# A change to a kernel

A Trainium2 kernel in raw Bass. Each change is traced through the code before it is run; then its result is given, and at the end why.

## The inputs

From the reference program:

~~~python
kernel_name = 'mk_decoder_preln_d1_seqx_r4_61b5e3'
~~~

The reference program's inputs, by name, type and shape:

~~~text
x: float32 [16, 256, 256]
ctx_1024: float32 [16, 256, 256]
L0_attn_Wk: float32 [256, 256]
L0_attn_bk: float32 [256]
L0_attn_Wv: float32 [256, 256]
L0_attn_bv: float32 [256]
L0_attn_Wq: float32 [256, 256]
L0_attn_bq: float32 [256]
L0_xattn_Wq: float32 [256, 1024]
L0_xattn_bq: float32 [1024]
L0_xattn_Wk: float32 [256, 1024]
L0_xattn_bk: float32 [1024]
L0_xattn_Wv: float32 [256, 1024]
L0_xattn_bv: float32 [1024]
L0_xattn_Wo: float32 [1024, 256]
L0_xattn_bo: float32 [256]
L0_ffn_W_up: float32 [64, 1024]
L0_ffn_A_up: float32 [64, 64, 32]
L0_ffn_B_up: float32 [64, 64, 32]
L0_ffn_scale_up: float32 [1]
L0_ffn_bias_up: float32 [4096]
L0_ffn_W_down: float32 [64, 4096]
L0_ffn_A_down: float32 [64, 32, 64]
L0_ffn_B_down: float32 [64, 32, 64]
L0_ffn_scale_down: float32 [1]
L0_ffn_bias_down: float32 [1024]
~~~

## The kernel

This version passes the check below. Parts that the changes do not touch are left out, as marked.

~~~python
import math
from contextlib import ExitStack
import numpy as np
import concourse.bass as bass
from concourse import mybir
F32 = mybir.dt.float32
I32 = mybir.dt.int32
U32 = mybir.dt.uint32
ALU = mybir.AluOpType
ACT = mybir.ActivationFunctionType
P = 128
BATCH, SEQ, DIM = 16, 256, 256
RT = SEQ // P
CT = DIM // P
HEADS, KEY = 16, 64
PAIRS = HEADS // 2
EXPERTS, TOPK = 64, 2
TOKENS = SEQ * DIM // 1024
D1, F1 = 32, 64
UP_TOK = P // D1
UP_GROUPS = TOKENS // UP_TOK
DN_TOK = 8
DN_GROUPS = TOKENS // DN_TOK
UP_SLOTS, DN_SLOTS = 4, 3
GROUPS = UP_GROUPS + DN_GROUPS
CHOOSERS = {"pool": {"up": range(0, 2), "dn": range(0, 0)},
            "dve": {"up": range(2, 5), "dn": range(0, 8)},
            "act": {"up": range(5, 8), "dn": range(8, 16)}}
LOADED = 4
CHOOSE_PARTS = 2
LN_EPS = 1e-5
BIG = 1.0e9
TOP = 3.0e38
def at(b, per_batch, k):
    return b * per_batch + k
def hold(eng, passed, sem, value):
    eng.wait_ge(sem, value)
    eng.sem_inc(passed, 1)
def spread(ap, axis, n):
    wide = ap.unsqueeze(axis)
    shape = list(wide.shape)
    shape[axis] = n
    return wide.to_broadcast(shape)
def decoder_layer(nc, t, out):
    ctx = ExitStack()
    with ctx:
        def sb(name, shape, dt=F32):
            return ctx.enter_context(nc.sbuf_tensor(name, shape, dt))
        def sem(name):
            return ctx.enter_context(nc.semaphore(name))
# ... lines 51 to 74 left out
        x = sb("x", [P, RT, DIM])
        x1 = sb("x1", [P, RT, DIM])
        x2 = sb("x2", [P, RT, DIM])
        ctxT = sb("ctxT", [P, CT, SEQ])
# ... lines 79 to 92 left out
        pair = [shared[:, 4, i * 256:(i + 1) * 256].rearrange("p (t d) -> p t d", t=RT) for i in (0, 1)]
        fpower = sb("fpower", [P, RT])
        fnorm = sb("fnorm", [P, RT])
        fscale = sb("fscale", [P, RT])
# ... lines 97 to 103 left out
        pre = [pre_both[i * F1:(i + 1) * F1, :] for i in (0, 1)]
        own = sb("own", [P, TOKENS * D1])
        A_UP, B_UP = TOPK * UP_TOK * F1, TOPK * F1
        A_DN, B_DN = DN_TOK * TOPK * D1, DN_TOK // 2 * TOPK * D1
        chosen_up = [sb(f"chosen_up{i}", [P, A_UP + B_UP]) for i in range(UP_SLOTS)]
        chosen_dn = [sb(f"chosen_dn{i}", [P, A_DN + B_DN]) for i in range(DN_SLOTS)]
        yT = sb("yT", [P, CT, SEQ])
        W = [sb(f"W{i}", [P, A_DN // 2]) for i in (0, 1)]
        top_val = sb("top_val", [F1, 8])
        top_idx = sb("top_idx", [F1, 8], U32)
        gap = sb("gap", [F1, 1])
        egap = sb("egap", [F1, 1])
        den = sb("den", [F1, 1])
        prob = sb("prob", [F1, TOPK])
        place = sb("place", [F1, TOPK])
        route_diag = sb("route_diag", [F1, 2 * TOKENS * TOPK])
        pm = sb("pm", [P, TOKENS])
        offsets = sb("offsets", [1, TOKENS * TOPK], I32)
        wnat = h[:, 0:1536].rearrange("p (i j c) -> p i j c", i=3, j=2)
        dft = h[:, 1536:2048].rearrange("p (j f) -> p j f", j=2)
        bv_wide = h[:, 2048:3072].rearrange("p (m n) -> p m n", m=PAIRS)
        bnat = h[:, 3072:3078].rearrange("p (j i) -> p j i", j=2)
        bo_row = h[0:1, 3328:3584]
        def bank(name):
            return ctx.enter_context(nc.psum_tensor(name, [P, 512], F32))
        TR, S0, S1, PT, O, FA, FB, G = (bank(n) for n in ("TR", "S0", "S1", "PT", "O", "FA", "FB", "G"))
        S, F, X = [S0, S1], [FA, FB], [O, TR]
        k_banks = v_banks = [S0, S1, PT, O]
        q_banks = [PT, O, FA, FB]
        fourier_tables, key_tables, attn_tables, ffn_tables = (
            sem("fourier_tables"), sem("key_tables"), sem("attn_tables"), sem("ffn_tables"))
        folded, folded_kept, bv_spread, bias_made, vals_ones, exponents = (
            sem("folded"), sem("folded_kept"), sem("bv_spread"), sem("bias_made"), sem("vals_ones"), sem("exponents"))
        x_loaded, ctx_loaded, out_stored = sem("x_loaded"), sem("ctx_loaded"), sem("out_stored")
        ln_stats = [sem(f"ln{i}_stats") for i in (1, 2, 3)]
        ln_moments = [sem(f"ln{i}_moments") for i in (1, 2, 3)]
        ln_rstd = [sem(f"ln{i}_rstd") for i in (1, 2, 3)]
        ln_done = [sem(f"ln{i}_done") for i in (1, 2, 3)]
        xn_turned, xnT_ready = sem("xn_turned"), sem("xnT_ready")
        proj_done = sem("proj_done")
        proj_kept = sem("proj_kept")
        straight, crossed, lane_fixed = sem("straight"), sem("crossed"), sem("lane_fixed")
        summed, Q_ready, Qsq_ready = sem("summed"), sem("Q_ready"), sem("Qsq_ready")
        inverse_done, fpower_kept = sem("inverse_done"), sem("fpower_kept")
        fnorm_step, fscale_ready = sem("fnorm_step"), sem("fscale_ready")
        x1_done, x1_biased, x2_done = sem("x1_done"), sem("x1_biased"), sem("x2_done")
# ... lines 150 to 155 left out
        chosen_act, chosen_dve, chosen_pool = sem("chosen_act"), sem("chosen_dve"), sem("chosen_pool")
        zeroed, x2_biased = sem("zeroed"), sem("x2_biased")
        logits_done, top_found, gap_exp = sem("logits_done"), sem("top_found"), sem("gap_exp")
        gap_ready, route_step, route_ready = sem("gap_ready"), sem("route_step"), sem("route_ready")
        route_spread, pm_ready, offsets_ready = sem("route_spread"), sem("pm_ready"), sem("offsets_ready")
        first_done, W_ready, second_done = sem("first_done"), sem("W_ready"), sem("second_done")
        hidden_in, h_ready, y_kept = sem("hidden_in"), sem("h_ready"), sem("y_kept")
        y_turned, out_ready = sem("y_turned"), sem("out_ready")
        result_free = sem("result_free")
        passed = sem("passed")
        FOURIER_LOADS = 6
        KEY_LOADS = 6
        ATTN_LOADS = 4
        FFN_LOADS = 9
        block = ctx.enter_context(nc.Block())
        def own_parts(n, il):
            dst = own[n * D1:(n + 1) * D1, :].rearrange("j (g n r c i) -> j n i c g r", n=UP_TOK, r=4, c=CT, i=4)
            src = xn3T[il * D1:(il + 1) * D1, :, :].rearrange("j c (g n r) -> j n c g r", n=UP_TOK, r=4)
            return dst[:, n, il], src[:, n]
        def share_of(name, layer):
            units = CHOOSERS[name][layer]
            return units, units.start * (UP_GROUPS if layer == "up" else DN_GROUPS)
        def fetch_offsets(held, kind, n, name):
            layer, g, step = ("up", n, 2 * F1) if n < UP_GROUPS else ("dn", n - UP_GROUPS, 2 * D1)
            if g % LOADED:
                return
            units, first = share_of(name, layer)
            first += g * len(units)
            values = nc.values_load_multi_w_load_instructions(
                offsets[0:1, first:first + LOADED * len(units)], engines=[kind], min_val=0, max_val=(EXPERTS - 1) * step,
                skip_runtime_bounds_check_because="an index of one of 64 logits times the table's step")[1]
            for i, value in enumerate(values):
                later, unit = divmod(i, len(units))
                held[later, units[unit]] = value
        def choose_up(copy, held, g, units):
            to = chosen_up[g % UP_SLOTS]
            for unit in units:
                n, k = divmod(unit, TOPK)
                a, b = (k * UP_TOK + n) * F1, A_UP + k * F1
                dst = to[n * D1:(n + 1) * D1, a:a + F1]
                dst = bass.AP(dst.tensor, dst.offset, [dst.ap[0], [b - a, 2], [1, F1]])
                src = experts_up[:, bass.ds(held[g % LOADED, unit], 2 * F1)]
                last = copy(dst, src.rearrange("p (m c) -> p m c", m=2))
            return last
        def choose_dn(copy, held, g, units):
            to = chosen_dn[g % DN_SLOTS]
            for unit in units:
                n, k = divmod(unit, TOPK)
                u, half = n // 2, n % 2
                a, b = ((u * TOPK + k) * 2 + half) * D1, A_DN + (u * TOPK + k) * D1
                dst = to[half * F1:(half + 1) * F1, a:a + D1]
                dst = bass.AP(dst.tensor, dst.offset, [dst.ap[0], [b - a, 2], [1, D1]])
                src = experts_dn[:, bass.ds(held[g % LOADED, unit], 2 * D1)]
                last = copy(dst, src.rearrange("p (m c) -> p m c", m=2))
            return last
        def both_halves(run, eng):
            run(0, None)
            with eng.Fori(0, BATCH - 1) as c:
                run(c + 1, c)
            run(None, BATCH - 1)
        ORDER = [("ln3_stats", None), ("ln1_stats", None), ("ln3", None), ("ln1", None),
                 ("k_proj", 0), ("k_proj", 1), ("k_proj", 2), ("ln3_turn", None), ("ln1_turn", None), ("k_proj", 3),
                 ("logits_up", None), ("route_top_up", None), ("f_proj", None),
                 ("product_kv", None), ("route_up", None), ("choose", (0, 0)), ("cumulate", None), ("v_proj", 0),
                 ("choose", (1, 0)), ("product_q", None), ("v_proj", 1), ("choose", (2, 0))]
        beside_up = {0: [("v_proj", 2)], 1: [("v_proj", 3), ("Q", None)], 3: [("inverse", None)], 5: [("power", None)],
                     6: [("fpower", None)], 7: [("x1", 0)], 8: [("x1", 1)],
                     9: [("ln2_stats", 0)], 10: [("ln2_stats", 1)], 12: [("ln2", 0)], 13: [("ln2", 1), ("ln2_turn", None)],
                     15: [("q_proj", 0)], 16: [("q_proj", 1)]}
        for g in range(UP_GROUPS + 1):
            ORDER.append(("up", g))
            if g + 3 < UP_GROUPS:
                ORDER.append(("choose", (g + 3, 0)))
            ORDER += beside_up.get(g, [])
        ORDER += [("logits_dn", None), ("route_top_dn", None)]
        for i in range(HEADS + 4):
            ORDER.append(("head", i))
            if i == 0:
                ORDER += [("q_proj", 2), ("route_dn", None)]
            if i == 1:
                ORDER.append(("q_proj", 3))
            if 2 <= i < 2 + 2 * DN_GROUPS:
                ORDER.append(("choose", (UP_GROUPS + (i - 2) // 2, i % 2)))
            if i >= 5:
                ORDER.append(("dn_second" if i % 2 == 0 else "dn_first", (i - 5) // 2))
        ORDER += [("wo", 0), ("dn_second", DN_GROUPS - 1), ("wo", 1), ("final", None), ("wo_add", None)]
        FFN_STEPS = {"ln3_stats", "ln3", "ln3_turn", "x2_bias", "logits_up", "route_top_up", "route_up", "choose", "up",
                     "logits_dn", "route_top_dn", "route_dn", "dn_first", "dn_second", "final"}
        def go(steps, b, c):
            for name, n in ORDER:
                which = c if name in FFN_STEPS else b
                if which is None or name not in steps:
                    continue
                if n is None:
                    steps[name](which)
                else:
                    steps[name](which, n)
        @block.sync
# ... lines 254 to 258 left out
            def load(b):
                if not isinstance(b, int) or b > 0:
                    sp.wait_ge(x1_done, at(b, 2, 0))
                    sp.wait_ge(proj_done, at(b, 15, -4))
                sp.dma_start(x[:, :, :], t["x"][b].rearrange("(t p) c -> p t c", p=P)).then_inc(x_loaded, 16)
                sp.dma_start(ctxT[:, :, :], t["ctxT"][b].rearrange("(t p) s -> p t s", p=P)).then_inc(ctx_loaded, 16)
            def store(c):
                sp.wait_ge(out_ready, at(c, 1, 1))
                sp.dma_start(out[c].rearrange("(t p) c -> p t c", p=P), xn3[:, :, :]).then_inc(out_stored, 16)
                sp.wait_ge(out_stored, at(c, 16, 16))
                sp.sem_inc(result_free, 1)
# ... lines 270 to 295 left out
        def _(pool):
# ... lines 297 to 303 left out
            def deviation(b, k):
                hold(pool, passed, ln_moments[k], at(b, 2, 2))
                pool.tensor_scalar(var_eps[:, k, :], moments[:, k, :, 1], LN_EPS, None, ALU.add).then_inc(ln_rstd[k], 1)
                pool.wait_ge(ln_rstd[k], at(b, 2, 1))
                pool.tensor_tensor(rstd[:, k, :], var_eps[:, k, :], inv_root[:, :], ALU.pow).then_inc(ln_rstd[k], 1)
            def fpower_root(b):
                pool.wait_ge(fpower_kept, at(b, 1, 1))
                pool.tensor_tensor(fnorm[:, :], fpower[:, :], root[:, :], ALU.pow).then_inc(fnorm_step, 1)
                hold(pool, passed, fnorm_step, at(b, 2, 1))
                pool.tensor_scalar(fnorm[:, :], fnorm[:, :], 1e-9, None, ALU.add).then_inc(fnorm_step, 1)
            def cross(b, k, left, left_sem, left_n, right):
                pool.wait_ge(left_sem, left_n)
                pool.wait_ge(proj_kept, at(b, 26, 12 + 2 * k))
                pool.tensor_tensor(prodB[:, 0:256], left[:, 0:256], right[:, 256:512], ALU.mult).then_inc(crossed, 1)
                pool.tensor_tensor(prodB[:, 256:512], left[:, 256:512], right[:, 0:256], ALU.mult).then_inc(crossed, 1)
                pool.wait_ge(straight, at(b, 2, k + 1))
                hold(pool, passed, crossed, at(b, 4, 2 * k + 2))
                to, zero = (0, 256) if k == 0 else (256, 0)
                pool.tensor_copy(prodB[0:1, to:to + 256], prodA[0:1, 256:512]).then_inc(lane_fixed, 1)
                pool.memset(prodB[0:1, zero:zero + 256], 0.0).then_inc(lane_fixed, 1)
                hold(pool, passed, lane_fixed, at(b, 6, 3 * k + 2))
                pool.memset(prodA[0:1, 256:512], 0.0).then_inc(lane_fixed, 1)
            def bias_x1(b):
                pool.wait_ge(ln_done[1], at(b, 2, 2))
                pool.wait_ge(bias_made, 1)
                pool.tensor_tensor(x1[:, :, :], x1[:, :, :], spread(out_bias[:, :], 1, RT), ALU.add).then_inc(x1_biased, 1)
            def bias_x2(c):
                pool.wait_ge(ffn_tables, 16 * FFN_LOADS)
                pool.wait_ge(ln_done[2], at(c, 2, 2))
                pool.tensor_tensor(x2[:, :, :], x2[:, :, :], spread(bias_dn[:, :], 1, RT), ALU.add).then_inc(x2_biased, 1)
            held = {}
            def choose(c, n_part):
                n = n_part[0]
                if n < UP_GROUPS:
                    fetch_offsets(held, mybir.EngineType.Pool, n, "pool")
                    if n >= UP_SLOTS:
                        hold(pool, passed, second_done, at(c, GROUPS, n - UP_SLOTS + 1))
                    choose_up(pool.tensor_copy, held, n, CHOOSERS["pool"]["up"]).then_inc(chosen_pool, 1)
            def route_up(c):
                hold(pool, passed, offsets_ready, at(c, 2, 1))
# ... lines 344 to 350 left out
        def _(act):
# ... lines 352 to 361 left out
            def k_proj(b, r):
                act.wait_ge(proj_done, at(b, 15, r + 1))
                for i in range(2):
                    m = 2 * r + i
                    act.activation(kT[:, m, :], k_banks[r][:, i * 256:(i + 1) * 256], ACT.Identity,
                                   bias=bk[:, m:m + 1]).then_inc(proj_kept, 1)
            def keep_xnT(b, k):
                act.wait_ge(xn_turned, at(b, 2, k))
                act.copy(xnT[:, :, :], TR[:, :].rearrange("p (c s) -> p c s", c=CT)).then_inc(xnT_ready, 1)
            def f_proj(b):
                for i, (dst, s) in enumerate(((kF, S0), (vF, S1), (qF, PT))):
                    act.wait_ge(proj_done, at(b, 15, 5 + i))
                    for half in range(2):
                        act.activation(dst[:, half * 256:(half + 1) * 256], s[:, half * 256:(half + 1) * 256],
                                       ACT.Identity, bias=bf[:, half, i:i + 1]).then_inc(proj_kept, 1)
            def v_proj(b, r):
                if isinstance(b, int) and r == 0:
                    act.wait_ge(vals_ones, 2)
                act.wait_ge(proj_done, at(b, 15, 8 + r))
                act.copy(vals[:, r // 2, (r % 2) * 8:(r % 2) * 8 + 8, 0:KEY],
                         v_banks[r][:, :].rearrange("p (h d) -> p h d", d=KEY)).then_inc(proj_kept, 1)
            def inverse(b):
                act.wait_ge(Q_ready, at(b, 2, 2))
                act.activation(Qsq, Q, ACT.Square).then_inc(Qsq_ready, 1)
            def q_proj(b, r):
                act.wait_ge(proj_done, at(b, 15, 12 + r))
                for i in range(2):
                    m = 2 * r + i
                    act.activation(qT[:, m, :], q_banks[r][:, i * 256:(i + 1) * 256], ACT.Identity,
                                   bias=bq_neg[:, m:m + 1], scale=-1.0 / math.sqrt(KEY)).then_inc(proj_kept, 1)
            def head(b, i):
                e = i - 2
# ... lines 394 to 405 left out
            def ln3(c):
                act.wait_ge(xn3_turned, at(c, 1, 1))
                act.copy(xn3T[:, :, :], FA[:, :].rearrange("p (c s) -> p c s", c=CT)).then_inc(xn3T_ready, 1)
            def spread_tokens(c):
                act.wait_ge(xn3T_ready, at(c, 1, 1))
                act.wait_ge(zeroed, 1 + UP_SLOTS + DN_SLOTS)
                for n in (0, 1):
                    for il in range(4):
                        act.copy(*own_parts(n, il)).then_inc(own_act, 1)
            def route_exp(c, layer):
                act.wait_ge(gap_ready, at(c, 2, layer + 1))
                act.activation(egap[:, :], gap[:, :], ACT.Exp).then_inc(gap_exp, 1)
            def route(c, layer):
                hold(act, passed, offsets_ready, at(c, 2, layer + 1))
            held = {}
            def choose(c, n_part):
                n, part = n_part
                layer = "up" if n < UP_GROUPS else "dn"
                units = CHOOSERS["act"][layer]
                if part == 0:
                    fetch_offsets(held, mybir.EngineType.Activation, n, "act")
                if n < UP_GROUPS:
                    choose_up(act.copy, held, n, units).then_inc(chosen_act, 1)
                else:
                    g = n - UP_GROUPS
                    if g >= DN_SLOTS and part == 0:
                        hold(act, passed, second_done, at(c, GROUPS, n - DN_SLOTS + 1))
                    cut = len(units) // CHOOSE_PARTS
                    last = choose_dn(act.copy, held, g, units[:cut] if part == 0 else units[cut:])
                    if part == CHOOSE_PARTS - 1:
                        last.then_inc(chosen_act, 1)
            def up(c, g):
                if g == 0:
                    return
                g -= 1
                act.wait_ge(hidden_in, at(c, 16, g + 1))
                cols = slice(g * UP_TOK * F1, (g + 1) * UP_TOK * F1)
                act.activation(h[0:F1, cols], pre[g % 2], ACT.Gelu).then_inc(h_ready, 1)
                above = h[F1:P, cols].rearrange("p (u c) -> p u c", c=2 * F1)[:, :, 0:2 * F1 - F1 // 2]
                shifted = pre[g % 2].rearrange("p (u c) -> p u c", c=2 * F1)[:, :, F1 // 2:2 * F1]
                act.activation(above, shifted, ACT.Gelu).then_inc(h_ready, 1)
            steps = {"k_proj": k_proj, "ln1_turn": lambda b: keep_xnT(b, 1), "f_proj": f_proj, "v_proj": v_proj,
                     "inverse": inverse, "ln2_turn": lambda b: keep_xnT(b, 2), "q_proj": q_proj, "head": head,
                     "ln3_turn": ln3, "logits_up": spread_tokens, "route_top_up": lambda c: route_exp(c, 0), "route_up": lambda c: route(c, 0),
                     "up": up, "route_top_dn": lambda c: route_exp(c, 1), "route_dn": lambda c: route(c, 1),
                     "choose": choose}
            both_halves(lambda b, c: go(steps, b, c), act)
        @block.tensor
        def _(pe):
            pe.wait_ge(fourier_tables, 16 * FOURIER_LOADS)
            for i, s in enumerate((S0, S1, PT)):
                for ct in range(CT):
                    for j in range(2):
# ... lines 459 to 488 left out
            def turn(b, k):
                pe.wait_ge(ln_done[k - 1], at(b, 2, 2))
                if k == 1:
                    pe.wait_ge(pair_kept, at(b, 8, 0))
                else:
                    pe.wait_ge(x1_done, at(b, 2, 2))
                for ct in range(CT):
                    for rt in range(RT):
                        mm = pe.transpose(TR[:, ct * 256 + rt * P:ct * 256 + (rt + 1) * P],
                                          xn[:, rt, ct * P:(ct + 1) * P], ident[:, :])
                mm.then_inc(xn_turned, 1)
            def f_proj(b):
                pe.wait_ge(xnT_ready, at(b, 2, 1))
                for i, s in enumerate((S0, S1, PT)):
                    pe.wait_ge(proj_kept, at(b, 26, 2 * i + 2))
                    for half in range(2):
                        for ct in range(CT):
                            mm = pe.matmul(s[:, half * 256:(half + 1) * 256], wf[:, ct, i, half * P:(half + 1) * P],
                                           xnT[:, ct, :], start=(ct == 0), stop=(ct == CT - 1))
                    mm.then_inc(proj_done, 1)
            def v_proj(b, r):
                if r == 0:
                    pe.wait_ge(attn_tables, 16 * ATTN_LOADS)
                pe.wait_ge(proj_kept, at(b, 26, 10 + 2 * r if r < 3 else 8))
                for ct in range(CT):
                    mm = pe.matmul(v_banks[r][:, :], ctxT[:, ct, (r // 2) * P:(r // 2 + 1) * P],
                                   wv[:, ct, (r % 2) * 512:(r % 2 + 1) * 512], start=(ct == 0), stop=(ct == CT - 1))
                mm.then_inc(proj_done, 1)
            def inverse(b):
                pe.wait_ge(Q_ready, at(b, 2, 2))
                pe.wait_ge(proj_kept, at(b, 26, 18))
                for rt in range(RT):
                    for half in range(2):
                        pe.matmul(O[:, rt * 256:(rt + 1) * 256], Q[:, half * 256 + rt * P:half * 256 + (rt + 1) * P],
                                  idft[:, half, :], start=(half == 0), stop=(half == 1))
            def power(b):
                pe.wait_ge(Qsq_ready, at(b, 1, 1))
                for rt in range(RT):
                    for half in range(2):
                        mm = pe.matmul(TR[:, rt:rt + 1], Qsq[:, half * 256 + rt * P:half * 256 + (rt + 1) * P],
                                       bin_weight[:, :], start=(half == 0), stop=(half == 1))
                mm.then_inc(inverse_done, 1)
            def q_proj(b, r):
                if r == 0:
                    pe.wait_ge(xnT_ready, at(b, 2, 2))
                if r == 1:
                    pe.wait_ge(x1_done, at(b, 2, 2))
                elif r == 0:
                    pe.wait_ge(proj_kept, at(b, 26, 17))
                for i in range(2):
                    m = 2 * r + i
# ... lines 540 to 543 left out
            def head(b, i):
                e = i - 3
                if 0 <= e < HEADS:
                    if e % 2 == 0:
                        pe.wait_ge(probsT_act, at(b, 8, e // 2 + 1))
                    else:
                        pe.wait_ge(probsT_dve, at(b, 8, e // 2 + 1))
                e = i - 2
# ... lines 552 to 556 left out
                if i < HEADS:
                    m, lo = i // 2, (i % 2) * KEY
                    if i % 4 == 0:
                        pe.wait_ge(proj_kept, at(b, 26, 20 + i // 2))
                    pe.matmul(S[i % 2][:, 0:P], qT[lo:lo + KEY, m, 0:P], kT[lo:lo + KEY, m, 0:P], start=True, stop=True)
                    pe.matmul(S[i % 2][:, P:3 * P], qT[lo:lo + KEY, m, P:2 * P], kT[lo:lo + KEY, m, :],
                              start=True, stop=True).then_inc(scores_done, 1)
                e = i - 3
                if 0 <= e < HEADS:
                    m = e // 2
                    if e % 2 == 0 and m >= 2:
                        pe.wait_ge(pair_kept, at(b, 8, m - 1))
                    to, o = X[m % 2], (e % 2) * RT * (KEY + 1)
                    p = probsT[e % 2]
                    pe.matmul(to[:, o:o + KEY + 1], p[:, 0:P], vals[:, 0, e, :], start=True, stop=True)
                    o += KEY + 1
                    pe.matmul(to[:, o:o + KEY + 1], p[:, P:2 * P], vals[:, 0, e, :], start=True, stop=False)
                    pe.matmul(to[:, o:o + KEY + 1], p[:, 2 * P:3 * P], vals[:, 1, e, :], start=False, stop=True)\
                      .then_inc(pv_done, 1)
                if i >= 5 and i % 2 == 1:
                    turn_pair(b, (i - 5) // 2)
            def turn_pair(b, m):
                pe.wait_ge(pair_normed, at(b, 8, m + 1))
                for rt in range(RT):
                    mm = pe.transpose(X[m % 2][:, rt * P:(rt + 1) * P], pair[m % 2][:, rt, :], ident[:, :])
                mm.then_inc(pair_turned, 1)
            def wo_proj(b, rt):
                for m in range(PAIRS):
                    if rt == 0 and m in (0, PAIRS - 1):
                        pe.wait_ge(pair_kept, at(b, 8, PAIRS - 1 if m == 0 else PAIRS))
                    mm = pe.matmul(O[:, rt * 256:(rt + 1) * 256], qT[:, m, rt * P:(rt + 1) * P], wo[:, m, :],
                                   start=(m == 0), stop=(m == PAIRS - 1))
                mm.then_inc(wo_done, 1)
            def ln3(c):
                pe.wait_ge(ln_done[2], at(c, 2, 2))
                for ct in range(CT):
                    for rt in range(RT):
                        mm = pe.transpose(FA[:, ct * 256 + rt * P:ct * 256 + (rt + 1) * P],
                                          xn3[:, rt, ct * P:(ct + 1) * P], ident[:, :])
                mm.then_inc(xn3_turned, 1)
            def logits_up(c):
                pe.wait_ge(xn3T_ready, at(c, 1, 1))
                pe.wait_ge(ffn_tables, 16 * FFN_LOADS)
                for r in range(UP_TOK):
                    for ct in range(CT):
                        n = r * CT + ct
                        rows = xn3T[:, ct, :].rearrange("p (n r) -> p r n", r=UP_TOK)[:, r, :]
                        mm = pe.matmul(G[0:F1, 0:EXPERTS], rows, r_up[:, n, :], start=(n == 0), stop=(n == 2 * UP_TOK - 1))
                mm.then_inc(logits_done, 1)
            def logits_dn(c):
                pe.wait_ge(h_ready, at(c, 32, 32))
                cols = h[:, :].rearrange("p (n two q) -> p two q n", n=TOKENS, two=2)
                for q in range(F1 // 2):
                    mm = pe.matmul(G[0:F1, 0:EXPERTS], cols[:, 0, q, :], r_dn[:, q, :], start=(q == 0), stop=(q == F1 // 2 - 1))
                mm.then_inc(logits_done, 1)
            def route(c, layer):
                pe.wait_ge(route_ready, at(c, 4, 2 * layer + 2))
                pe.matmul(G[:, 128:384], ones[0:F1, :], route_diag[:, :], start=True, stop=True).then_inc(route_spread, 1)
            def up(c, g):
                if g < UP_GROUPS:
                    pe.wait_ge(chosen_act, at(c, GROUPS, g + 1))
                    pe.wait_ge(chosen_dve, at(c, GROUPS, g + 1))
                    pe.wait_ge(chosen_pool, at(c, UP_GROUPS, g + 1))
                    if g == 0:
                        pe.wait_ge(own_act, at(c, 8, 8))
                        pe.wait_ge(own_dve, at(c, 8, 8))
                    pe.matmul(F[g % 2][:, 0:B_UP], own[:, g * P:(g + 1) * P], chosen_up[g % UP_SLOTS][:, A_UP:A_UP + B_UP],
                              start=True, stop=True).then_inc(first_done, 1)
                if g >= 1:
                    g -= 1
                    pe.wait_ge(W_ready, at(c, GROUPS, g + 1))
                    if g >= 2:
                        pe.wait_ge(hidden_in, at(c, 16, g - 1))
                    else:
                        pe.wait_ge(pm_ready, at(c, 6, 4))
                    n = UP_TOK * F1
                    for k in range(TOPK):
                        mm = pe.matmul(G[g % 2 * F1:(g % 2 + 1) * F1, 0:n], W[g % 2][:, k * F1:(k + 1) * F1],
                                       chosen_up[g % UP_SLOTS][:, k * n:(k + 1) * n], start=(k == 0), stop=(k == TOPK - 1))
                    mm.then_inc(second_done, 1)
            def dn_first(c, g):
                pe.wait_ge(chosen_act, at(c, GROUPS, UP_GROUPS + g + 1))
                hold(pe, passed, chosen_dve, at(c, GROUPS, UP_GROUPS + g + 1))
                w = TOPK * D1
                for u in range(DN_TOK // 2):
                    both = h[:, (g * DN_TOK // 2 + u) * 2 * F1:(g * DN_TOK // 2 + u + 1) * 2 * F1]
                    for half, token in enumerate((both[0:F1, 0:F1], both[F1:P, F1 // 2:F1 // 2 + F1])):
                        rows = slice(half * F1, (half + 1) * F1)
                        mm = pe.matmul(F[g % 2][rows, u * w:(u + 1) * w], token,
                                       chosen_dn[g % DN_SLOTS][rows, A_DN + u * w:A_DN + (u + 1) * w], start=True, stop=True)
                mm.then_inc(first_done, 1)
            def dn_second(c, g):
                pe.wait_ge(W_ready, at(c, GROUPS, UP_GROUPS + g + 1))
                if g >= 2:
                    pe.wait_ge(y_kept, at(c, 32, 4 * g - 4))
                else:
                    pe.wait_ge(pm_ready, at(c, 6, 6))
                for u in range(DN_TOK // 2):
                    for k in range(TOPK):
                        n = u * TOPK + k
                        mm = pe.matmul(G[g % 2 * F1:g % 2 * F1 + D1, u * 2 * D1:(u + 1) * 2 * D1], W[g % 2][:, n * D1:(n + 1) * D1],
                                       chosen_dn[g % DN_SLOTS][:, n * 2 * D1:(n + 1) * 2 * D1],
                                       start=(k == 0), stop=(k == TOPK - 1))
                mm.then_inc(second_done, 1)
            def final(c):
                pe.wait_ge(y_kept, at(c, 32, 32))
                for rt in range(RT):
                    for ct in range(CT):
                        mm = pe.transpose(FA[:, rt * 256 + ct * P:rt * 256 + (ct + 1) * P],
                                          yT[:, ct, rt * P:(rt + 1) * P], ident[:, :])
                mm.then_inc(y_turned, 1)
            steps = {"k_proj": k_proj, "ln1_turn": lambda b: turn(b, 1), "f_proj": f_proj, "v_proj": v_proj,
                     "inverse": inverse, "power": power, "ln2_turn": lambda b: turn(b, 2), "q_proj": q_proj, "head": head, "wo": wo_proj,
                     "ln3_turn": ln3, "logits_up": logits_up, "route_up": lambda c: route(c, 0), "up": up,
                     "logits_dn": logits_dn, "route_dn": lambda c: route(c, 1), "dn_first": dn_first,
# ... lines 672 to 674 left out
        def _(dve):
            dve.wait_ge(key_tables, 16 * KEY_LOADS)
            dve.tensor_copy(bv_wide, spread(bv[:, :], 2, P)).then_inc(bv_spread, 1)
            def ln_moments_of(b, k, src, rts=range(RT)):
                for rt in rts:
                    dve.bn_stats(stats[:, k, rt, :], src[:, rt, :]).then_inc(ln_stats[k], 1)
                for rt in rts:
                    hold(dve, passed, ln_stats[k], at(b, 2, rt + 1))
                    dve.bn_aggr(moments[:, k, rt, :], stats[:, k, rt, :]).then_inc(ln_moments[k], 1)
            def layernorm(b, k, src, dst, rts=range(RT)):
                if 0 in rts:
                    dve.wait_ge(ln_rstd[k], at(b, 2, 2))
                for rt in rts:
                    dve.tensor_scalar(dst[:, rt, :], src[:, rt, :], moments[:, k, rt, 0:1], rstd[:, k, rt:rt + 1],
                                      ALU.subtract, ALU.mult).then_inc(ln_done[k], 1)
            def ln1_stats(b):
                dve.wait_ge(x_loaded, at(b, 16, 16))
                ln_moments_of(b, 0, x)
            def product_kv(b):
                dve.wait_ge(proj_kept, at(b, 26, 12))
                dve.tensor_tensor(prodA, kF, vF, ALU.mult).then_inc(straight, 1)
            def cumulate(b):
                dve.wait_ge(lane_fixed, at(b, 6, 3))
                dve.tensor_tensor_scan(KV[:, 0:256], prodA[:, 0:256], prodA[:, 256:512], 0.0, ALU.add, ALU.subtract)\
                   .then_inc(summed, 1)
                dve.tensor_tensor_scan(KV[:, 256:512], prodB[:, 0:256], prodB[:, 256:512], 0.0, ALU.add, ALU.add)\
                   .then_inc(summed, 1)
            def product_q(b):
                dve.wait_ge(summed, at(b, 2, 2))
                dve.wait_ge(proj_kept, at(b, 26, 14))
                dve.tensor_tensor(prodA, KV, qF, ALU.mult).then_inc(straight, 1)
            def spectrum(b):
                dve.wait_ge(lane_fixed, at(b, 6, 6))
                dve.tensor_tensor(Q[:, 0:256], prodA[:, 0:256], prodA[:, 256:512], ALU.add).then_inc(Q_ready, 1)
                dve.tensor_tensor(Q[:, 256:512], prodB[:, 256:512], prodB[:, 0:256], ALU.subtract).then_inc(Q_ready, 1)
            def fpower_keep(b):
                dve.wait_ge(inverse_done, at(b, 1, 1))
                dve.tensor_copy(fpower[:, :], TR[:, 0:RT]).then_inc(fpower_kept, 1)
            def residual1(b, rt):
                if rt == 0:
                    dve.wait_ge(fnorm_step, at(b, 2, 2))
                    dve.reciprocal(fscale[:, :], fnorm[:, :]).then_inc(fscale_ready, 1)
                    dve.wait_ge(fscale_ready, at(b, 1, 1))
                dve.scalar_tensor_tensor(x1[:, rt, :], O[:, rt * 256:(rt + 1) * 256], fscale[:, rt:rt + 1],
                                         x[:, rt, :], ALU.mult, ALU.add).then_inc(x1_done, 1)
            def ln2_stats(b, rt):
                dve.wait_ge(x1_done, at(b, 2, rt + 1))
                ln_moments_of(b, 1, x1, [rt])
# ... lines 723 to 744 left out
            def wo_add(b):
                dve.wait_ge(wo_done, at(b, 2, 2))
                dve.wait_ge(x1_biased, at(b, 1, 1))
                dve.wait_ge(out_ready, at(b, 1, 0))
                dve.tensor_tensor(x2[:, :, :], O[:, :].rearrange("p (t c) -> p t c", t=RT), x1[:, :, :], ALU.add)\
                   .then_inc(x2_done, 1)
            def ln3_stats(c):
                dve.wait_ge(x2_done, at(c, 1, 1))
                ln_moments_of(c, 2, x2)
            def ln3(c):
                dve.wait_ge(result_free, at(c, 1, 1))
                layernorm(c, 2, x2, xn3)
            def spread_tokens(c):
                dve.wait_ge(xn3T_ready, at(c, 1, 1))
                dve.wait_ge(zeroed, 1 + UP_SLOTS + DN_SLOTS)
                for n in (2, 3):
                    for il in range(4):
                        dve.tensor_copy(*own_parts(n, il)).then_inc(own_dve, 1)
            def route_top(c, layer):
                step = 2 * F1 if layer == 0 else 2 * D1
                hold(dve, passed, logits_done, at(c, 2, layer + 1))
                dve.max(top_val[:, :], G[0:F1, 0:EXPERTS]).then_inc(top_found, 1)
# ... lines 767 to 769 left out
                dve.wait_ge(top_found, at(c, 4, 2 * layer + 2))
                dve.tensor_scalar(place[:, :], top_idx[:, 0:TOPK], float(step), None, ALU.mult).then_inc(route_step, 1)
                dve.wait_ge(gap_exp, at(c, 2, layer + 1))
                dve.tensor_scalar(den[:, :], egap[:, :], 1.0, None, ALU.add).then_inc(route_step, 1)
                dve.wait_ge(route_step, at(c, 8, 4 * layer + 2))
                dve.reciprocal(prob[:, 0:1], den[:, :]).then_inc(route_step, 1)
# ... lines 776 to 783 left out
            def route_keep(c, layer):
                dve.wait_ge(route_spread, at(c, 2, layer + 1))
                n = UP_TOK if layer == 0 else DN_TOK
                groups = TOKENS // n
                of = G[0:1, 256:384].rearrange("p (g u) -> p g u", g=groups)
                for name in CHOOSERS:
                    units, start = share_of(name, "up" if layer == 0 else "dn")
                    if len(units) > 0:
                        to = offsets[:, start:start + groups * len(units)].rearrange("p (g u) -> p g u", g=groups)
                        last = dve.tensor_copy(to, of[:, :, units.start:units.stop])
                last.then_inc(offsets_ready, 1)
                n = UP_TOK if layer == 0 else 2
                width, groups = P // n, TOKENS // n
                for j in range(n):
                    rows = slice(j * width, (j + 1) * width)
                    dve.tensor_copy(pm[rows, 0:groups * TOPK].rearrange("p (g k) -> p g k", k=TOPK),
                                    G[rows, 128:256].rearrange("p (g n k) -> p n g k", n=n, k=TOPK)[:, j])\
                       .then_inc(pm_ready, 1)
            def route(c, layer):
                route_keep(c, layer)
                hold(dve, passed, offsets_ready, at(c, 2, layer + 1))
            held = {}
            def choose(c, n_part):
                n, part = n_part
                layer = "up" if n < UP_GROUPS else "dn"
                units = CHOOSERS["dve"][layer]
                if part == 0:
                    fetch_offsets(held, mybir.EngineType.DVE, n, "dve")
                if n < UP_GROUPS:
                    choose_up(dve.tensor_copy, held, n, units).then_inc(chosen_dve, 1)
                else:
                    g = n - UP_GROUPS
                    cut = len(units) // CHOOSE_PARTS
                    last = choose_dn(dve.tensor_copy, held, g, units[:cut] if part == 0 else units[cut:])
                    if part == CHOOSE_PARTS - 1:
                        last.then_inc(chosen_dve, 1)
            def weigh(c, n, width, per_group):
                up_layer = n < UP_GROUPS
                g = n if up_layer else n - UP_GROUPS
                dve.wait_ge(first_done, at(c, GROUPS, n + 1))
                if g == 0:
                    dve.wait_ge(pm_ready, at(c, 6, 4 if up_layer else 6))
                cols = per_group * width
                dve.tensor_tensor(W[g % 2][:, 0:cols].rearrange("p (s w) -> p s w", w=width),
                                  F[g % 2][:, 0:cols].rearrange("p (s w) -> p s w", w=width),
                                  spread(pm[:, g * per_group:(g + 1) * per_group], 2, width), ALU.mult).then_inc(W_ready, 1)
            def up(c, g):
                if g < UP_GROUPS:
                    weigh(c, g, F1, TOPK)
                if g >= 1:
                    g -= 1
                    dve.wait_ge(second_done, at(c, GROUPS, g + 1))
                    if g >= 2:
                        dve.wait_ge(h_ready, at(c, 32, 2 * g - 2))
                    n = UP_TOK * F1
                    side = slice(g % 2 * F1, (g % 2 + 1) * F1)
                    dve.scalar_tensor_tensor(pre[g % 2].rearrange("p (n o) -> p n o", o=F1),
                                             G[side, 0:n].rearrange("p (n o) -> p n o", o=F1),
                                             scale_up[side, 0:1], spread(bias_up[side, :], 1, UP_TOK),
                                             ALU.mult, ALU.add).then_inc(hidden_in, 1)
            def keep_y(c, g):
                dve.wait_ge(second_done, at(c, GROUPS, UP_GROUPS + g + 1))
                rows = DN_TOK * 4
                y = G[g % 2 * F1:g % 2 * F1 + D1, 0:DN_TOK * D1].rearrange("p (s c i) -> p i c s", c=CT, i=4)
                for il in range(4):
                    dve.tensor_copy(yT[il * D1:(il + 1) * D1, :, g * rows:(g + 1) * rows], y[:, il]).then_inc(y_kept, 1)
            def final(c):
                dve.wait_ge(x2_biased, at(c, 1, 1))
                dve.wait_ge(y_turned, at(c, 1, 1))
                dve.scalar_tensor_tensor(xn3[:, :, :], FA[:, :].rearrange("p (t c) -> p t c", t=RT), scale_dn[:, 0:1],
                                         x2[:, :, :], ALU.mult, ALU.add).then_inc(out_ready, 1)
            steps = {"ln1_stats": ln1_stats, "ln1": lambda b: layernorm(b, 0, x, xn), "product_kv": product_kv,
                     "cumulate": cumulate, "product_q": product_q, "Q": spectrum, "fpower": fpower_keep, "x1": residual1,
                     "ln2_stats": ln2_stats, "ln2": lambda b, rt: layernorm(b, 1, x1, xn, [rt]), "head": head, "wo_add": wo_add,
                     "ln3_stats": ln3_stats, "ln3": ln3, "logits_up": spread_tokens,
                     "route_top_up": lambda c: route_top(c, 0), "route_up": lambda c: route(c, 0), "up": up,
                     "route_top_dn": lambda c: route_top(c, 1), "route_dn": lambda c: route(c, 1),
                     "dn_first": lambda c, g: weigh(c, UP_GROUPS + g, D1, DN_TOK // 2 * TOPK), "dn_second": keep_y,
                     "final": final, "choose": choose}
            both_halves(lambda b, c: go(steps, b, c), dve)
def constants():
# ... lines 865 to 877 left out
    slopes = np.array([start * start ** i for i in range(HEADS)], np.float32)
    rel = ((SEQ - P + np.arange(P))[:, None, None] - np.arange(SEQ)[None, None, :]).astype(np.float32)
    alibi = slopes[None, :, None] * rel
    neg_bias = np.where(rel >= 0, -alibi, np.float32(BIG))
    made = {"dft": dft, "idft": inv.T, "bin_weight": weight, "neg_bias": neg_bias, "ident": np.eye(P)}
    return {k: np.ascontiguousarray(v, dtype=np.float32) for k, v in made.items()}
def kernel(**inputs):
    import concourse.bacc as bacc
    from concourse.bass_utils import run_bass_kernel_spmd
    a = {k: np.asarray(v) for k, v in inputs.items()}
    E = EXPERTS
    def columns(v):
        return v.reshape(-1, P).T
    arrays = {
        "x": a["x"],
# ... lines 893 to 896 left out
        "xbq": columns(a["L0_xattn_bq"]), "xbk": columns(a["L0_xattn_bk"]), "xbv": columns(a["L0_xattn_bv"]),
        "xbo": a["L0_xattn_bo"][None, :],
        "r_up": a["L0_ffn_W_up"].T.reshape(UP_TOK * CT, P, E).transpose(1, 0, 2),
        "r_dn": a["L0_ffn_W_down"].reshape(E, 2, F1 // 2, F1).transpose(1, 3, 2, 0).reshape(P, F1 // 2, E),
        "experts_up": np.stack([a["L0_ffn_A_up"], a["L0_ffn_B_up"]], 1).transpose(3, 0, 1, 2).reshape(D1, -1),
        "experts_dn": np.stack([a["L0_ffn_A_down"], a["L0_ffn_B_down"]], 1).transpose(3, 0, 1, 2).reshape(F1, -1),
        "bias_up": np.tile(a["L0_ffn_bias_up"].reshape(F1, F1).T, (2, 1)),
        "bias_dn": np.tile(a["L0_ffn_bias_down"].reshape(4, DIM), (P // 4, 1)),
# ... lines 905 to 909 left out
    t = {k: nc.dram_tensor(f"in_{k}", v.shape, mybir.dt.from_np(v.dtype), kind="ExternalInput").ap() for k, v in arrays.items()}
    out = nc.dram_tensor("out", (BATCH, SEQ, DIM), F32, kind="ExternalOutput").ap()
# ... lines 912 to 915 left out
~~~

## The check

Each version is built for the chip and then run in the instruction-level simulator with its race detector on. The run must end, and the outputs must be finite and agree with the reference within bounds. A version can fail by a data race, a semaphore race, a deadlock, NaN or inf, wrong values, a read of memory that it has not written, or a refusal by the build. The simulator fills memory that was never written with NaN and refuses most reads of bytes that still belong to an earlier tile.

## Change 1, to the kernel above

~~~diff
--- before.py
+++ after.py
@@ -21,7 +21,8 @@
 UP_GROUPS = TOKENS // UP_TOK
 DN_TOK = 8
 DN_GROUPS = TOKENS // DN_TOK
-UP_SLOTS, DN_SLOTS = 4, 3
+UP_SLOTS, DN_SLOTS = 5, 3
+UP_SKEW = 2
 GROUPS = UP_GROUPS + DN_GROUPS
 CHOOSERS = {"pool": {"up": range(0, 2), "dn": range(0, 0)},
             "dve": {"up": range(2, 5), "dn": range(0, 8)},
@@ -128,6 +129,7 @@
             return ctx.enter_context(nc.psum_tensor(name, [P, 512], F32))
         TR, S0, S1, PT, O, FA, FB, G = (bank(n) for n in ("TR", "S0", "S1", "PT", "O", "FA", "FB", "G"))
         S, F, X = [S0, S1], [FA, FB], [O, TR]
+        up_F = [FA, FB, S0]
         k_banks = v_banks = [S0, S1, PT, O]
         q_banks = [PT, O, FA, FB]
         fourier_tables, key_tables, attn_tables, ffn_tables = (
@@ -172,6 +174,9 @@
             dst = own[n * D1:(n + 1) * D1, :].rearrange("j (g n r c i) -> j n i c g r", n=UP_TOK, r=4, c=CT, i=4)
             src = xn3T[il * D1:(il + 1) * D1, :, :].rearrange("j c (g n r) -> j n c g r", n=UP_TOK, r=4)
             return dst[:, n, il], src[:, n]
+        def up_W(g):
+            start = g // 2 % 2 * B_UP
+            return W[g % 2][:, start:start + B_UP]
         def share_of(name, layer):
             units = CHOOSERS[name][layer]
             return units, units.start * (UP_GROUPS if layer == "up" else DN_GROUPS)
@@ -219,10 +224,9 @@
                  ("product_kv", None), ("route_up", None), ("choose", (0, 0)), ("cumulate", None), ("v_proj", 0),
                  ("choose", (1, 0)), ("product_q", None), ("v_proj", 1), ("choose", (2, 0))]
         beside_up = {0: [("v_proj", 2)], 1: [("v_proj", 3), ("Q", None)], 3: [("inverse", None)], 5: [("power", None)],
-                     6: [("fpower", None)], 7: [("x1", 0)], 8: [("x1", 1)],
-                     9: [("ln2_stats", 0)], 10: [("ln2_stats", 1)], 12: [("ln2", 0)], 13: [("ln2", 1), ("ln2_turn", None)],
-                     15: [("q_proj", 0)], 16: [("q_proj", 1)]}
-        for g in range(UP_GROUPS + 1):
+                     6: [("fpower", None)], 7: [("x1", 0), ("x1", 1)], 8: [("ln2_stats", 0), ("ln2_stats", 1)],
+                     10: [("ln2", 0), ("ln2", 1)], 11: [("ln2_turn", None)], 14: [("q_proj", 0)], 16: [("q_proj", 1)]}
+        for g in range(UP_GROUPS + UP_SKEW):
             ORDER.append(("up", g))
             if g + 3 < UP_GROUPS:
                 ORDER.append(("choose", (g + 3, 0)))
@@ -435,9 +439,9 @@
                     if part == CHOOSE_PARTS - 1:
                         last.then_inc(chosen_act, 1)
             def up(c, g):
-                if g == 0:
+                g -= UP_SKEW
+                if g < 0:
                     return
-                g -= 1
                 act.wait_ge(hidden_in, at(c, 16, g + 1))
                 cols = slice(g * UP_TOK * F1, (g + 1) * UP_TOK * F1)
                 act.activation(h[0:F1, cols], pre[g % 2], ACT.Gelu).then_inc(h_ready, 1)
@@ -509,7 +513,7 @@
             def v_proj(b, r):
                 if r == 0:
                     pe.wait_ge(attn_tables, 16 * ATTN_LOADS)
-                pe.wait_ge(proj_kept, at(b, 26, 10 + 2 * r if r < 3 else 8))
+                pe.wait_ge(proj_kept, at(b, 26, 10 + 2 * r if r < 3 else 15))
                 for ct in range(CT):
                     mm = pe.matmul(v_banks[r][:, :], ctxT[:, ct, (r // 2) * P:(r // 2 + 1) * P],
                                    wv[:, ct, (r % 2) * 512:(r % 2 + 1) * 512], start=(ct == 0), stop=(ct == CT - 1))
@@ -620,10 +624,10 @@
                     if g == 0:
                         pe.wait_ge(own_act, at(c, 8, 8))
                         pe.wait_ge(own_dve, at(c, 8, 8))
-                    pe.matmul(F[g % 2][:, 0:B_UP], own[:, g * P:(g + 1) * P], chosen_up[g % UP_SLOTS][:, A_UP:A_UP + B_UP],
+                    pe.matmul(up_F[g % 3][:, 0:B_UP], own[:, g * P:(g + 1) * P], chosen_up[g % UP_SLOTS][:, A_UP:A_UP + B_UP],
                               start=True, stop=True).then_inc(first_done, 1)
-                if g >= 1:
-                    g -= 1
+                g -= UP_SKEW
+                if g >= 0:
                     pe.wait_ge(W_ready, at(c, GROUPS, g + 1))
                     if g >= 2:
                         pe.wait_ge(hidden_in, at(c, 16, g - 1))
@@ -631,7 +635,7 @@
                         pe.wait_ge(pm_ready, at(c, 6, 4))
                     n = UP_TOK * F1
                     for k in range(TOPK):
-                        mm = pe.matmul(G[g % 2 * F1:(g % 2 + 1) * F1, 0:n], W[g % 2][:, k * F1:(k + 1) * F1],
+                        mm = pe.matmul(G[g % 2 * F1:(g % 2 + 1) * F1, 0:n], up_W(g)[:, k * F1:(k + 1) * F1],
                                        chosen_up[g % UP_SLOTS][:, k * n:(k + 1) * n], start=(k == 0), stop=(k == TOPK - 1))
                     mm.then_inc(second_done, 1)
             def dn_first(c, g):
@@ -823,15 +827,14 @@
                 dve.wait_ge(first_done, at(c, GROUPS, n + 1))
                 if g == 0:
                     dve.wait_ge(pm_ready, at(c, 6, 4 if up_layer else 6))
-                cols = per_group * width
-                dve.tensor_tensor(W[g % 2][:, 0:cols].rearrange("p (s w) -> p s w", w=width),
-                                  F[g % 2][:, 0:cols].rearrange("p (s w) -> p s w", w=width),
+                to, first = (up_W(g), up_F[g % 3][:, 0:B_UP]) if up_layer else (W[g % 2][:, :], F[g % 2][:, 0:A_DN // 2])
+                dve.tensor_tensor(to.rearrange("p (s w) -> p s w", w=width), first.rearrange("p (s w) -> p s w", w=width),
                                   spread(pm[:, g * per_group:(g + 1) * per_group], 2, width), ALU.mult).then_inc(W_ready, 1)
             def up(c, g):
                 if g < UP_GROUPS:
                     weigh(c, g, F1, TOPK)
-                if g >= 1:
-                    g -= 1
+                g -= UP_SKEW
+                if g >= 0:
                     dve.wait_ge(second_done, at(c, GROUPS, g + 1))
                     if g >= 2:
                         dve.wait_ge(h_ready, at(c, 32, 2 * g - 2))
~~~

### Trace

1. Hunks in order.
- `UP_SLOTS` 4→5 and `UP_SKEW = 2`: one more `chosen_up` buffer of 640 fp32, 2560 bytes a partition.
- `up_F = [FA, FB, S0]`: bank S0 joins the up phase.
- `up_W(g)`: 128-column halves of `W[g % 2]`.
- `beside_up`: x1, ln2_stats, ln2, ln2_turn and q_proj 0 move earlier; the up loop has 18 trips.
- ACT `up`: lag 1→2.
- PE `v_proj(3)`: waits `proj_kept` 15, was 8.
- PE `up`: first matmul into `up_F[g % 3]`, second lags 2 and reads `up_W(g)`.
- DVE `weigh` and `up`: same banks and halves, lag 2.

2. Sizes. TOKENS=64, UP_GROUPS=16, DN_GROUPS=8, GROUPS=24; A_UP=512, B_UP=128, A_DN=512, and W is 256 wide. `up_W` starts at 0 or 128, so it ends at 128 or 256. The down case covers 256 columns, equal to the old 8·32. The up case covers 128 = 2·64. The rearranges with w=64 or 32 divide evenly.

3. Do the counts of the 18 trips close? PE up(0) and up(1) issue only first(0) and first(1). Up(2) issues first(2), then second(0). Up(15) issues first(15), second(13); up(16) and up(17) issue second(14) and second(15). DVE and ACT run groups 0..15 at trips 2..17. Thus `second_done`, `hidden_in` and `h_ready` still rise by 16 (up part), 16 and 32 per batch, matching `at(c, 16, ...)` and `at(c, 32, 32)`.

4. Can the engines lock? At trip t, DVE does weigh(t) on `first_done` t+1, then waits second_done t-1 (group t-2). PE gives it after `W_ready` t-1, from trip t-2, and `hidden_in` t-3 (group t-4), also from DVE's trip t-2. DVE's h_ready wait for group t-2 covers group t-4, which ACT makes at its trip t-2 from hidden_in t-3. Every supplier is at trip t or earlier with an acyclic order inside the trip. For t=5: PE first(5), second(3) needs W_ready 4 and hidden_in 2; both exist from trips 3 and 4.

5. Is a `chosen_up` slot overwritten while PE reads it? After up(t), choose(t+3) writes slot (t+3)%5, last used by group t-2. ACT has waited hidden_in t-1, which DVE raises only after second_done for group t-2. DVE itself has waited second_done t-1. Pool holds on `n - UP_SLOTS + 1`: for n=5 that is 1, group 0; for n=15 it is 11, group 10. Trips 0 and 1 fill slots 3 and 4, untouched in this batch; the prior batch's groups ended before its down phase and before this batch's `offsets_ready`. The slot reuse is exact at distance five.

6. Does Pool's wait block PE? first(n) needs chosen_pool n+1, and choose(n) needs group n-5, which PE issues at trip n-3. That precedes first(n).

7. Are halves of W overwritten? Groups 0,1,2,3 use W0 low, W1 low, W0 high, W1 high; group 4 returns to W0 low. Before weigh(4), DVE in up(3) waited second_done 2, covering group 0's second() and more. In general weigh(g) follows second_done for group g-3. For the down layer, weigh writes all of W[0] after DVE up(17) waited second_done 16. For the next batch's weigh(0), keep_y(7) has waited second_done 24. Closed by the line `dve.wait_ge(second_done, at(c, GROUPS, g + 1))`.

8. Are the three first banks safe? first(g) overwrites what weigh(g-3) read. PE up(g-1) waited `W_ready` for group g-3. Example: first(5) into S0 follows W_ready 3, i.e. weigh(2) complete. No other PE write uses FA or FB in the window: q_proj 2 and 3 follow head 0 and head 1, after PE has waited W_ready 16.

9. Does S0 meet another user? v_proj(0) writes S0 before up(0); ACT reads it and raises proj_kept to 8+6+1=15. PE's first access for FFN is first(2), and v_proj(3), placed after up(1), waits exactly 15. So ACT's read is complete before trip 2. With b None, v_proj is absent, but S0's last readers are the earlier batch's heads, whose results PE consumed before `wo`. At the far end, weigh(14) reads S0, and PE waits W_ready 15 and 16 before head 0 writes `S[0]`. With c None there are no up writes.

10. Can the new v_proj(3) wait hang? ACT reaches v_proj(0) before choose(1) and needs only proj_done 8, `vals_ones` in the first batch and its own earlier steps. PE has issued v_proj(0) and v_proj(1) earlier. It needs nothing from trip 1. Bank O needed 8, and 15 includes that.

11. G. second(g) writes rows of side g%2 after hidden_in g-1, so group g-2's read of that side is complete. Group g-1 sits on the other 64 partitions, another pair of quadrants, which the Trainium skill's PSUM page lets two engines touch at the same time. Groups 0 and 1 wait `pm_ready` 4, after route_keep's reads. logits_dn waits h_ready 32, after every hidden read.

12. Moved side work. x1(0), x1(1) at 7 follow fpower at 6; Pool's choose(9) before its fpower root needs second_done 5, given at PE trip 6. ln2_stats at 8 waits x1_done 1 and 2. ln2 at 10 waits `ln_rstd[1]`; Pool's step table is left out, but a deviation placed at either name is behind choose(11), needing group 6, or choose(13), needing group 8, both given by trip 10. PE turn at 11 waits ln_done 2 and x1_done 2, so TR's fpower copy is over. q_proj 0 at 14 waits xnT_ready 2 and proj_kept 17, freeing PT; q_proj 1 at 16 waits x1_done 2, freeing O. The ACT order agrees: ln2_turn at 11, q_proj 0 at 14.

13. `pre` and `h`. DVE writes pre[g%2] after h_ready 2g-2, meaning ACT is done with group g-2. Unchanged in terms of g.

14. Initialisation and space. The waits use `1 + UP_SLOTS + DN_SLOTS` = 9; the memset lines are left out, and whether they follow the list length is not visible. Total SBUF cannot be formed since many declarations are left out; visible buffers and tables make it well filled, and 2560 bytes are added. This stays a residual risk.

15. Weighing. No printed line gives a fault. The riskiest new access is first(2) into S0 over v_proj(0)'s result; `pe.wait_ge(proj_kept, at(b, 26, 10 + 2 * r if r < 3 else 15))` closes it, and W_ready closes the return to head 0. The expected result is a pass, with the unseen space total and zeroing loop as the main doubts.

Verdict before the run: it passes the check (chance of passing: 88 in 100).

### Result

The version passed the check.

## Why change 1 passed

A near version failed with a data race:

~~~text
PsumBankConflict: PSUM bank conflict (core 0): PE WRITE(FA) and the earlier DVE READ(FA) both use PSUM bank 5, partitions 0-31, and nothing orders them: the earlier instruction is DVE instruction #162 and engine PE is only synchronized with DVE instructions through #161.
Prior Instruction I-5176 : DVE TensorTensor wait:S[pm_ready]>=R[DVE_tmp_5173] out=[dt.float32@W0_set:[[256, 128], [1, 128]]] in=[dt.float32@FA_set:[[512, 128], [1, 128]], dt.float32@pm_set:[[64, 128], [1, 2], [0, 64]]] op=AluOpType.mult  update:S[W_ready]++1
[cut]
~~~

From that version to this one (the hunks that bear on the fault; one other is left out):

~~~diff
--- before.py
+++ after.py
@@ -130,4 +130,5 @@
         TR, S0, S1, PT, O, FA, FB, G = (bank(n) for n in ("TR", "S0", "S1", "PT", "O", "FA", "FB", "G"))
         S, F, X = [S0, S1], [FA, FB], [O, TR]
+        up_F = [FA, FB, S0]
         k_banks = v_banks = [S0, S1, PT, O]
         q_banks = [PT, O, FA, FB]
@@ -174,7 +175,7 @@
             src = xn3T[il * D1:(il + 1) * D1, :, :].rearrange("j c (g n r) -> j n c g r", n=UP_TOK, r=4)
             return dst[:, n, il], src[:, n]
-        def up_part(two, g):
+        def up_W(g):
             start = g // 2 % 2 * B_UP
-            return two[g % 2][:, start:start + B_UP]
+            return W[g % 2][:, start:start + B_UP]
         def share_of(name, layer):
             units = CHOOSERS[name][layer]
@@ -513,5 +514,5 @@
                 if r == 0:
                     pe.wait_ge(attn_tables, 16 * ATTN_LOADS)
-                pe.wait_ge(proj_kept, at(b, 26, 10 + 2 * r if r < 3 else 8))
+                pe.wait_ge(proj_kept, at(b, 26, 10 + 2 * r if r < 3 else 15))
                 for ct in range(CT):
                     mm = pe.matmul(v_banks[r][:, :], ctxT[:, ct, (r // 2) * P:(r // 2 + 1) * P],
@@ -624,5 +625,5 @@
                         pe.wait_ge(own_act, at(c, 8, 8))
                         pe.wait_ge(own_dve, at(c, 8, 8))
-                    pe.matmul(up_part(F, g), own[:, g * P:(g + 1) * P], chosen_up[g % UP_SLOTS][:, A_UP:A_UP + B_UP],
+                    pe.matmul(up_F[g % 3][:, 0:B_UP], own[:, g * P:(g + 1) * P], chosen_up[g % UP_SLOTS][:, A_UP:A_UP + B_UP],
                               start=True, stop=True).then_inc(first_done, 1)
                 g -= UP_SKEW
@@ -827,5 +828,5 @@
                 if g == 0:
                     dve.wait_ge(pm_ready, at(c, 6, 4 if up_layer else 6))
-                to, first = (up_part(W, g), up_part(F, g)) if up_layer else (W[g % 2][:, :], F[g % 2][:, 0:A_DN // 2])
+                to, first = (up_W(g), up_F[g % 3][:, 0:B_UP]) if up_layer else (W[g % 2][:, :], F[g % 2][:, 0:A_DN // 2])
                 dve.tensor_tensor(to.rearrange("p (s w) -> p s w", w=width), first.rearrange("p (s w) -> p s w", w=width),
                                   spread(pm[:, g * per_group:(g + 1) * per_group], 2, width), ALU.mult).then_inc(W_ready, 1)
~~~

The easiest place to break is `first(g)` into a PSUM bank that DVE may still be reading. In PE `up`, the matmul for group g is issued before that trip's `pe.wait_ge(W_ready, at(c, GROUPS, g + 1))`. With `UP_SKEW = 2`, the previous trip's wait proves only weigh(g-3) complete. `up_F[g % 3]` makes g-3 exactly the bank's last user, so `first(3)` into FA follows `W_ready` 1.

The near version kept two banks and gave alternate groups different 128-column halves through `up_part(F, g)`. There `first(2)` writes FA while nothing orders it after weigh(0). The message shows the DVE read of FA into W0 with its `pm_ready` wait, which is weigh(0); the PE write is likely `first(2)`. Disjoint columns do not help: the message treats bank 5, partitions 0-31, as one resource, and the Trainium skill's PSUM page says that two engines collide per bank and quadrant, whichever columns they touch.

The third bank brings S0 in, which `v_proj(0)` also uses. The raised wait of `v_proj(3)`, 8 + 6 + 1 = 15, stands before `first(2)` and proves that ACT has emptied S0. No run shows that wait removed. `W_ready` 15 covers weigh(14), the last S0 read, before head 0.

On a chip. No chip run of this version is shown, and a pass in the simulator leaves that open.

The trace in hindsight. The forecast was right. Step 8 decided it, with the `W_ready` wait for group g-3, and step 9 closed the new use of S0. Step 4 is false in "both exist from trips 3 and 4": `W_ready` 4 is weigh(3) and `hidden_in` 2 is group 1, both from DVE trip 3. Step 12's Pool placement and step 14's zeroing loop and space total rested on left-out lines; the pass settles that the build fits and that the checker finds no fault there.

To carry over. When a pipeline's lag grows by one group, recount which earlier read the PE's last wait proves complete before it writes a PSUM bank again; splitting the bank by columns gives no extra slot, and a borrowed bank needs a wait for its previous reader.
